# A change to a kernel

A Trainium2 kernel in raw Bass. Each change is traced through the code before it is run; then its result is given, and at the end why.

## The inputs

The reference program's inputs, by name, type and shape:

~~~text
L0_attn_hidden_states: float32 [4, 512, 512]
L0_attn_in_proj_w: float32 [2368, 512]
L0_attn_conv_w: float32 [1280, 1, 4]
L0_attn_conv_b: float32 [1280]
L0_attn_dt_bias: float32 [64]
L0_attn_A_log: float32 [64]
L0_attn_D: float32 [64]
L0_attn_norm_w: float32 [1024]
L0_attn_out_proj_w: float32 [512, 1024]
L0_ffn_SU_ug: float32 [512]
L0_ffn_SU_dp: float32 [2048]
L0_ffn_Wscale_ug: float32 [4096]
L0_ffn_Wscale_dp: float32 [512]
L0_ffn_W_up: float32 [2048, 512]
L0_ffn_W_gate: float32 [2048, 512]
L0_ffn_W_down: float32 [512, 2048]
~~~

## The kernel

This version passes the check below. Parts that the changes do not touch are left out, as marked.

~~~python
from contextlib import ExitStack
import math
import numpy as np
import concourse.bass as bass
from concourse import mybir
F32 = mybir.dt.float32
F32R = mybir.dt.float32r
ALU = mybir.AluOpType
ACT = mybir.ActivationFunctionType
P = 128
BATCH, SEQ, HID = 4, 512, 512
TOK = BATCH * SEQ
NT = TOK // P
KH = HID // P
FF = 2048
CH = 256
NC = FF // CH
FB = FF // P
G = TOK // 512
TPG = 512 // P
INTER, STATE, HEADS, HDIM = 1024, 128, 64, 16
NB = INTER // P
HPB = P // HDIM
NIN = 2 * NB + 3
BI_B, BI_C, BI_DT = 2 * NB, 2 * NB + 1, 2 * NB + 2
NCK = SEQ // P
EPS = 1e-5
C_H, C_I4, C_I2, C_END = 0, P, P + 4 * P, P + 4 * P + HEADS
_c = np.cumsum([0, KH, FB, 1, 1, NB, 40, 10, NB, HID]).tolist()
P_SUG, P_SUD, P_ALOG, P_DTB, P_D, P_CW, P_CB, P_NW, P_WDP, P_END = _c
PASSES = ((0, 0), (0, 1), (1, 0))
def wait(eng, sem, value):
    if isinstance(value, int) and value <= 0:
        return
    eng.wait_ge(sem, value)
def run(steps):
    for _ in steps:
        pass
class Chain:
    def __init__(self, eng, sem, base=0):
        self.eng, self.sem, self.n, self.base = eng, sem, 0, base
    def done(self, ins):
        self.n += 1
        ins.then_inc(self.sem, 1)
    def sync(self):
        wait(self.eng, self.sem, self.base + self.n)
    def step(self, ins):
        self.done(ins)
        self.sync()
def program(nc, x, wug, wsc, wdn, win, wout, cst, par, out):
    ug_s = nc.dram_tensor("ug_split", [NC, P, 2 * KH * 2 * CH], F32, kind="Internal").ap()
    dn_s = nc.dram_tensor("dn_split", [NC, P, 2 * 2 * HID], F32, kind="Internal").ap()
    in_s = nc.dram_tensor("in_split", [NIN + 1, P, 2 * HID], F32, kind="Internal").ap()
    out_s = nc.dram_tensor("out_split", [NB, P, 2 * HID], F32, kind="Internal").ap()
    with ExitStack() as ctx:
        res = ctx.enter_context(nc.sbuf_tensor("res", [P, NT, HID], F32))
        cs = ctx.enter_context(nc.sbuf_tensor("cs", [P, C_END], F32))
        pr = ctx.enter_context(nc.sbuf_tensor("pr", [P, P_END], F32))
        sug = ctx.enter_context(nc.sbuf_tensor("sug", [P, KH], F32))
        sud = ctx.enter_context(nc.sbuf_tensor("sud", [P, FB], F32))
        acol = ctx.enter_context(nc.sbuf_tensor("acol", [P, 1], F32))
        i2r = ctx.enter_context(nc.sbuf_tensor("i2r", [P, HEADS], F32R))
        ones = ctx.enter_context(nc.sbuf_tensor("ones", [P, P], F32))
        banks = [ctx.enter_context(nc.psum_tensor(f"bank{i}", [P, 512], F32)) for i in range(8)]
# ... lines 65 to 70 left out
def store(nc, s, out):
    with ExitStack() as ctx:
        s_out = ctx.enter_context(nc.semaphore("st_out"))
        block = ctx.enter_context(nc.Block())
        @block.sync
        def _(sp):
            sp.dma_start(out.rearrange("(t p) n -> p t n", p=P), s["res"][:]).then_inc(s_out, 16)
            sp.wait_ge(s_out, 16)
def prepare(nc, s, x, wug, wdn, win, wout, cst, par, ug_s, dn_s, in_s, out_s):
    res, cs, pr, banks = s["res"], s["cs"], s["pr"], s["banks"]
    with ExitStack() as ctx:
        def sb(name, shape, dt=F32):
            return ctx.enter_context(nc.sbuf_tensor(name, shape, dt))
        def sem(name):
            return ctx.enter_context(nc.semaphore(name))
# ... lines 86 to 98 left out
        H = cs[:, C_H:C_H + P]
        NP = 7
        STAGES = FB.bit_length() - 1
        QD = FB // 4
        block = ctx.enter_context(nc.Block())
        def stored(eng, piece):
            wait(eng, s_st[piece % 2], 16 * (piece // 2 + 1) if piece >= 0 else 0)
        def ext(i):
            return (win if i < 5 else wout), (in_s if i < 5 else out_s), (i if i < 5 else i - 5)
        def put_ext(sp, i):
            piece = NC + i
            _, dst, at = ext(i)
            sp.dma_start(dst[4 * at:4 * at + 4].rearrange("b p (h n) -> p h b n", h=2),
                         wo[:, piece % 2].bitcast(F32)).then_inc(s_st[piece % 2], 16)
        def down_stored(eng, q):
            piece = NC + NP + q
            par_ = piece % 2
            before = (piece - 2) // 2 + 1 if q < 2 else (NC + NP + 1 - par_) // 2 + 2 * (q // 2)
            wait(eng, s_st[par_], 16 * before)
        @block.sync
        def _(sp):
# ... lines 120 to 130 left out
            for i in range(NP):
                piece = NC + i
                src, _, at = ext(i)
                if i < 2:
                    wait(sp, s_t1, 2 * (NC - 1 + i))
                else:
                    wait(sp, s_clo, i - 1)
                sp.dma_start(raw[:, piece % 2], src[4 * at:4 * at + 4].rearrange("b p n -> p b n")).then_inc(s_raw[piece % 2], 16)
                if i < 2:
                    wait(sp, s_lo, KH * (NC - 1 + i))
                    sp.dma_start(ug_s[NC - 2 + i], wo[:, piece % 2].rearrange("p h k n -> p (h k n)").bitcast(F32)).then_inc(s_st[piece % 2], 16)
                else:
                    put_ext(sp, i - 2)
            for i in (NP - 2, NP - 1):
# ... lines 145 to 158 left out
        def _(pool):
            for c in range(NC):
                wait(pool, s_raw[c % 2], 16 * (c // 2 + 1))
                wait(pool, s_t2, 2 * (c - 1))
                for n, op in enumerate((ALU.add, ALU.subtract)):
                    pool.tensor_tensor(t1[:, c % 2, n::2, :], raw[:, c % 2, 0::2, :], raw[:, c % 2, 1::2, :], op).then_inc(s_t1, 1)
        @block.tensor
        def _(pe):
            pe.wait_ge(s_par, 32)
            for c in range(NC):
                pe.wait_ge(s_t2, 2 * (c + 1))
                for k in range(KH):
                    wait(pe, s_lo, KH * (c - 2) + k + 1)
                    pe.matmul(banks[4 * (c % 2) + k][:], H, t2[:, c % 2, k, :], start=True, stop=True).then_inc(s_mm, 1)
            src = da if STAGES % 2 == 0 else db
            pe.wait_ge(s_bf, 2 * STAGES)
            for j in range(FB):
                if j < 8:
                    pe.wait_ge(s_lo, KH * (NC - 2) + j + 1)
                else:
                    pe.wait_ge(s_dsc, j - 7)
                pe.matmul(banks[j % 8][:], H, src[:, j, :], start=True, stop=True).then_inc(s_dm, 1)
        @block.scalar
        def _(act):
# ... lines 183 to 191 left out
            for i in range(NP):
# ... lines 193 to 195 left out
                for k in range(4):
                    scale = pr[:, P_NW + 4 * (i - 5) + k:P_NW + 4 * (i - 5) + k + 1] if i >= 5 else 1.0
                    act.activation(wo[:, piece % 2, 0, k, :], raw[:, piece % 2, k, :], ACT.Copy,
                                   scale=scale).then_inc(s_chi, 1)
# ... lines 200 to 206 left out
        def _(dve):
            dve.memset(s["ones"][:], 1.0).then_inc(s_c, 1)
            dve.wait_ge(s_par, 32)
            dve.tensor_scalar(s["sug"][:], pr[:, P_SUG:P_SUG + KH], 1.0 / math.sqrt(HID), None, ALU.mult).then_inc(s_c, 1)
            dve.tensor_scalar(s["sud"][:], pr[:, P_SUD:P_SUD + FB], 0.5 / math.sqrt(FF), None, ALU.mult).then_inc(s_c, 1)
            dve.tensor_copy(s["i2r"][:], cs[:, C_I2:C_I2 + HEADS]).then_inc(s_c, 1)
            dve.wait_ge(s_ex, 1)
            dve.tensor_scalar(s["acol"][:], s["acol"][:], -1.0, None, ALU.mult).then_inc(s_c, 1)
            dve.wait_ge(s_c, 5)
            def butterfly(st):
                a, b = (da, db) if st % 2 == 0 else (db, da)
                w = 1 << st
                src = a[:].rearrange("p (u t w) n -> p u t (w n)", t=2, w=w)
                dst = b[:].rearrange("p (u t w) n -> p u t (w n)", t=2, w=w)
                wait(dve, s_bf, 2 * st)
                for t, op in enumerate((ALU.add, ALU.subtract)):
                    dve.tensor_tensor(dst[:, :, t, :], src[:, :, 0, :], src[:, :, 1, :], op).then_inc(s_bf, 1)
# ... lines 224 to 238 left out
            for i in range(NP):
                piece = NC + i
                dve.wait_ge(s_chi, 4 * (i + 1))
                for k in range(4):
                    scale = pr[:, P_NW + 4 * (i - 5) + k:P_NW + 4 * (i - 5) + k + 1] if i >= 5 else 1.0
                    ins = dve.scalar_tensor_tensor(wo[:, piece % 2, 1, k, :], raw[:, piece % 2, k, :], scale,
                                                   wo[:, piece % 2, 0, k, :].bitcast(F32), ALU.mult, ALU.subtract)
# ... lines 246 to 257 left out
def rsqrt(eng, ch, y, v, t, scale=1.0):
    I32 = mybir.dt.int32
    ch.step(eng.tensor_scalar(v, v, scale, EPS, ALU.mult, ALU.add))
    ch.step(eng.tensor_scalar(y.bitcast(I32), v.bitcast(I32), 1, None, ALU.arith_shift_right))
    ch.done(eng.tensor_scalar(v, v, -0.5, None, ALU.mult))
    ch.sync()
    ch.step(eng.tensor_scalar(y.bitcast(I32), y.bitcast(I32), -1.0, float(0x5F3759DF), ALU.mult, ALU.add))
    for _ in range(4):
        ch.step(eng.tensor_tensor(t, y, y, ALU.mult))
        ch.step(eng.tensor_tensor(t, t, v, ALU.mult))
        ch.step(eng.scalar_tensor_tensor(y, t, 1.5, y, ALU.add, ALU.mult))
def normalize(dve, st, mv, xn, tiles, ch, free):
# ... lines 270 to 276 left out
    ch.step(dve.tensor_tensor(d, st[:, :, 1], st[:, :, 4], ALU.subtract))
    ch.done(dve.tensor_scalar(mean, mean, 0.5, None, ALU.mult))
    ch.step(dve.scalar_tensor_tensor(d, d, 0.25, d, ALU.mult, ALU.mult))
    ch.step(dve.scalar_tensor_tensor(var, var, 1.0 / HID, d, ALU.mult, ALU.add))
# ... lines 281 to 285 left out
def ffn(nc, s, tag, ug_s, dn_s, wsc):
    res, cs, banks = s["res"], s["cs"], s["banks"]
    with ExitStack() as ctx:
        def sb(name, shape, dt=F32):
            return ctx.enter_context(nc.sbuf_tensor(f"f{tag}_{name}", shape, dt))
        def sem(name):
            return ctx.enter_context(nc.semaphore(f"f{tag}_{name}"))
# ... lines 293 to 305 left out
        U, D, T = banks[0:4], banks[4:6], banks[6:8]
        block = ctx.enter_context(nc.Block())
        @block.sync
        def _(sp):
            def load(c, p):
                wait(sp, s_d, 16 * (c - 1))
                wait(sp, s_wu[p], 0 if isinstance(c, int) else 32)
                for dst, src, landed in ((wu[p][:].rearrange("p h k n -> p (h k n)").bitcast(F32), ug_s, s_wu),
                                         (sc[p][:], wsc, s_wu),
                                         (wd[p][:].rearrange("p h k n -> p (h k n)").bitcast(F32), dn_s, s_wd)):
                    sp.dma_start(dst, src[bass.ds(c, 1)].rearrange("c p n -> (c p) n")).then_inc(landed[p], 16)
# ... lines 317 to 322 left out
        def _(pe):
            def turn(g):
                for i in range(TPG):
                    t = TPG * g + i
                    pe.wait_ge(s_xn, t + 1)
                    wait(pe, s_xlo, t - 1)
                    for k in range(KH):
                        ins = pe.transpose(T[i % 2][:, k * P:(k + 1) * P], xn[:, i, k * P:(k + 1) * P], cs[:, C_I4:C_I4 + P])
                    ins.then_inc(s_tr, 1)
            def up(n, c2, m):
# ... lines 333 to 337 left out
                for j in range(4):
                    wait(pe, s_sil if j < 2 else s_h, 2 * n - 1 + j % 2)
                    for k in range(KH):
                        for a, b in PASSES:
# ... lines 342 to 344 left out
            def down(n, c2, m):
                g, p = m % 4, m // 4
                if g == 0:
                    pe.wait_ge(s_wd[p], 16 * c2 + 16)
                pe.wait_ge(s_lo, 2 * n + 2)
                for t in range(TPG):
                    wait(pe, s_acc, 4 * n + t - 1)
                    for j in range(2):
                        for a, b in PASSES:
                            ins = pe.matmul(D[t % 2][:], hb[:, m % 2, a, j, t * P:(t + 1) * P], wd[p][:, b, j, :],
                                            start=(j == 0 and (a, b) == PASSES[0]), stop=(j == 1 and (a, b) == PASSES[-1]))
                    ins.then_inc(s_d, 1)
            def body(c2):
                first = isinstance(c2, int)
                for m in range(8):
                    n = 8 * c2 + m
                    up(n, c2, m)
                    if first and m < 3:
                        turn(m + 1)
                    if m:
                        down(n - 1, c2, m - 1)
                    elif not first:
                        down(n - 1, c2 - 1, 7)
            turn(0)
# ... lines 369 to 374 left out
            def turn(g):
                for i in range(TPG):
                    t = TPG * g + i
                    act.wait_ge(s_tr, t + 1)
                    act.copy(xT[:, 0, :, t * P:(t + 1) * P], T[i % 2][:].rearrange("p (k n) -> p k n", k=KH)).then_inc(s_xhi, 1)
# ... lines 380 to 383 left out
                    if m % 4 == 0:
                        act.wait_ge(s_wu[p], 32 * c2 + 32)
                    for j in range(2):
                        act.wait_ge(s_u, 4 * n + j + 1)
                        wait(act, s_h, 2 * n - 1 + j)
                        act.activation(sil[:, j, :], U[j][:], ACT.Silu, scale=sc[p][:, j:j + 1]).then_inc(s_sil, 1)
                    for j in range(2):
                        act.wait_ge(s_h, 2 * n + j + 1)
                        wait(act, s_d, 4 * n - 4)
                        act.copy(hb[:, m % 2, 0, j, :], hf[:, j, :]).then_inc(s_hi, 1)
                    if first and m < 3:
                        turn(m + 1)
            turn(0)
            body(0)
            with act.Fori(1, NC // 2) as c2:
                body(c2)
        @block.vector
        def _(dve):
            own = Chain(dve, s_own)
            def rows(g):
                def free(i):
                    wait(dve, s_tr, TPG * (g - 1) + i + 1)
                    return s_xn
                wait(dve, s_xn, TPG * g)
                run(normalize(dve, st, mv, xn, [res[:, TPG * g + i, :] for i in range(TPG)], own, free))
            def turn(g):
                for i in range(TPG):
                    t = TPG * g + i
                    dve.wait_ge(s_xhi, t + 1)
                    at = slice(t * P, (t + 1) * P)
                    dve.tensor_tensor(xT[:, 1, :, at], T[i % 2][:].rearrange("p (k n) -> p k n", k=KH),
                                      xT[:, 0, :, at].bitcast(F32), ALU.subtract).then_inc(s_xlo, 1)
            def add(n, m):
                for t in range(TPG):
                    dve.wait_ge(s_d, 4 * n + t + 1)
                    r = res[:, TPG * (m % 4) + t, :]
                    dve.tensor_tensor(r, D[t % 2][:], r, ALU.add).then_inc(s_acc, 1)
            def body(c2):
                first = isinstance(c2, int)
                for m in range(8):
                    n, p = 8 * c2 + m, m // 4
                    if first and m < 3:
                        rows(m + 1)
                    if m % 4 == 0:
                        dve.wait_ge(s_wu[p], 32 * c2 + 32)
                    for j in range(2):
                        dve.wait_ge(s_sil, 2 * n + j + 1)
                        dve.wait_ge(s_u, 4 * n + j + 3)
                        wait(dve, s_hi, 2 * n - 1 + j)
                        wait(dve, s_lo, 2 * n - 1 + j)
                        dve.scalar_tensor_tensor(hf[:, j, :], U[2 + j][:], sc[p][:, 2 + j:3 + j], sil[:, j, :],
                                                 ALU.mult, ALU.mult).then_inc(s_h, 1)
                    for j in range(2):
                        dve.wait_ge(s_hi, 2 * n + j + 1)
                        dve.tensor_tensor(hb[:, m % 2, 1, j, :], hf[:, j, :], hb[:, m % 2, 0, j, :].bitcast(F32),
                                          ALU.subtract).then_inc(s_lo, 1)
                    if first and m < 3:
                        turn(m + 1)
                    if not (first and m == 0):
                        add(n - 1, (m - 1) % 8)
            rows(0)
            turn(0)
            body(0)
            with dve.Fori(1, NC // 2) as c2:
                body(c2)
            add(4 * NC - 1, 7)
def mixer(nc, s, in_s, out_s):
    res, cs, pr, banks, i2r, ones = s["res"], s["cs"], s["pr"], s["banks"], s["i2r"], s["ones"]
    RING = 4
    LCONV = 2 + NB
    POOL_M = {0: (2, 3), 1: (2, 3)}
    MIX = (0, 2, 1, 1, 1, 1, 1)
    FIRST = 5
    USES = ([("in", 0, n) for n in range(FIRST, NIN)] + [("in", 1, n) for n in range(FIRST)]
            + [("out", 0, b) for b in range(NB)])
    LEAD = [u for u in USES if u[1]]
    LAST = [u for u in USES if not u[1]]
    with ExitStack() as ctx:
        def sb(name, shape, dt=F32):
            return ctx.enter_context(nc.sbuf_tensor(f"m_{name}", shape, dt))
        def sem(name):
            return ctx.enter_context(nc.semaphore(f"ms_{name}"))
        xn, st, mv = sb("xn", [P, TPG, HID]), sb("st", [P, TPG, 6]), sb("mv", [P, 4, TPG])
        xT = sb("xT", [P, 2, KH, SEQ], F32R)
        ring = [sb(f"w{i}", [P, 2, HID], F32R) for i in range(RING)]
        xr = sb("xr", [P, 2, SEQ + 4])
        cv = sb("cv", [P, 2, SEQ])
        xc, zs = sb("xc", [P, 2, SEQ]), sb("zs", [P, 2, SEQ])
        Bf, Cf = sb("Bf", [P, SEQ]), sb("Cf", [P, SEQ])
        du, de, dw, dl, dtf = (sb(n, [P, SEQ]) for n in ("du", "de", "dw", "dl", "dtf"))
        da = sb("da", [P, SEQ])
        ec = sb("ec", [P, SEQ])
        aS, eS = sb("aS", [P, SEQ], F32R), sb("eS", [P, SEQ], F32R)
        dg = sb("dg", [HEADS, 2, HEADS])
        GT = sb("GT", [P, SEQ])
        Bt = sb("Bt", [P, 3, STATE])
        dd = sb("dd", [P, 6 * HEADS])
        xp = sb("xp", [P, 2, NCK, HPB, 32])
        L = sb("L", [P, 2, 4, SEQ])
        xd = sb("xd", [P, 2, 3, P])
        sta = sb("sta", [P, 2, 3, P])
        ex, z, y = sb("ex", [P, 2, SEQ]), sb("z", [P, 2, SEQ]), sb("y", [P, 2, SEQ])
        yh = sb("yh", [P, NB, 2, SEQ], F32R)
        sq, ss = sb("sq", [P, SEQ]), sb("ss", [P, SEQ])
        rr = sb("rr", [P, 3 * TPG])
        i2x = sb("i2x", [P, INTER], F32R)
        (s_xn, s_tr, s_xhi, s_xlo, s_in, s_os, s_pev, s_raw, s_cv, s_xcv, s_zs, s_u, s_e, s_ln, s_a, s_ah, s_eh,
         s_nu, s_dw, s_dt, s_as, s_ec, s_es, s_dg, s_G, s_B, s_D, s_gt, s_bt, s_dd, s_X, s_xp, s_A, s_sc,
         s_xd, s_mv, s_mp, s_Y, s_S, s_st, s_O, s_E, s_ex, s_y, s_z, s_yf, s_ss, s_yh, s_yl, s_V, s_v,
         s_op, s_fin, s_own, s_po, s_z0) = (sem(n) for n in (
             "xn tr xhi xlo in os pev raw cv xcv zs u e ln a ah eh nu dw dt as ec es dg G B D gt bt dd X xp A sc "
             "xd mv mp Y S st O E ex y z yf ss yh yl V v op fin own po z0").split())
        s_w = [sem(f"w{i}") for i in range(RING)]
        PB, A, Y, X, S, O = banks[0:2], banks[2:4], banks[4], banks[5], banks[6], banks[7]
        OUT = [PB[0], PB[1], S, Y]
        I = cs[:, C_I4:C_I4 + P]
        order = [BI_DT, BI_B, BI_C] + [i for b in range(NB) for i in (NB + b, b)]
        def ck(c):
            return slice(c * P, (c + 1) * P)
        def slot(use):
            return USES.index(use) % RING
        def loaded(q, use, uses):
            count = lambda some: sum(slot(u) == slot(use) for u in some)
            return 16 * (count(LEAD) + count(USES) * q + count(uses[:uses.index(use)]) + 1)
        def used(q, use):
            what, on, n = use
            if what == "in":
                return s_in, NIN * (q + on) + n + 1
            if n < NB - 1:
                return s_os, (NB - 1) * q + n + 1
            return s_op, TPG * (q + 1)
        block = ctx.enter_context(nc.Block())
        def over_sequences(eng, ahead, body):
            ahead(0)
            body(0, USES)
            with eng.Fori(1, BATCH - 1) as q:
                body(q, USES)
            body(BATCH - 1, LAST)
        @block.sync
        def _(sp):
            def load(use):
                what, _, n = use
                src = in_s[order[n]] if what == "in" else out_s[n]
                sp.dma_start(ring[slot(use)][:].rearrange("p h n -> p (h n)").bitcast(F32), src).then_inc(s_w[slot(use)], 16)
            def ahead(q):
                for i, use in enumerate(LEAD):
                    if i >= RING:
                        wait(sp, *used(-1, LEAD[i - RING]))
                    load(use)
            def body(q, uses):
                first = isinstance(q, int) and q == 0
                for use in uses:
                    before = [(q, u) for u in uses[:uses.index(use)] if slot(u) == slot(use)]
                    before = before or [(q - 1, u) for u in USES if slot(u) == slot(use) and (u in LEAD or not first)]
                    if before:
                        wait(sp, *used(*before[-1]))
                    load(use)
            over_sequences(sp, ahead, body)
        @block.tensor
        def _(pe):
            def in_proj(q, n, value):
                at = slot(("in", int(n < FIRST), n))
                w = ring[at][:].rearrange("p h (k m) -> p h k m", k=KH)
                for k in range(KH):
                    for i, (a, b) in enumerate(PASSES):
                        if k == 0 and i == 0:
                            pe.wait_ge(s_w[at], value)
                            pe.wait_ge(s_xlo, TPG * (q + 1))
                            wait(pe, s_pev, NIN * q + n - 1 if n >= 2 else NIN * q)
                        ins = pe.matmul(PB[n % 2][:], w[:, a, k, :], xT[:, b, k, :],
                                        start=(k == 0 and i == 0), stop=(k == KH - 1 and i == 2))
                        if k == KH - 1 and i == 2:
                            ins.then_inc(s_in, 1)
                        yield
            def turn(q):
                for i in range(TPG):
                    pe.wait_ge(s_xn, TPG * q + i + 1)
                    wait(pe, s_xlo, TPG * q + i - 1)
                    wait(pe, s_pev, NIN * q)
                    for k in range(KH):
                        ins = pe.transpose(PB[i % 2][:, ck(k)], xn[:, i, ck(k)], I)
                    ins.then_inc(s_tr, 1)
            def prepare_heads(q):
                pe.wait_ge(s_xcv, LCONV * q + 2)
                wait(pe, s_z, NB * q)
                for c in range(NCK):
                    ins = pe.matmul(O[:, ck(c)], Bf[:, ck(c)], Cf[:, ck(c)], start=True, stop=True)
                ins.then_inc(s_G, 1)
                yield
                pe.wait_ge(s_gt, q + 1)
                for c in range(3):
                    ins = pe.transpose(O[:, ck(c)], Bf[:, ck(c)], I)
                ins.then_inc(s_B, 1)
                yield
                pe.wait_ge(s_dt, q + 1)
                wait(pe, s_ex, NB * q)
                pe.wait_ge(s_dg, q + 1)
                for i in range(2):
                    pe.matmul(X[:, HEADS * (4 + i):HEADS * (5 + i)], ones[0:HEADS, :], dg[:, i, :], start=True, stop=True)
                for c in range(NCK):
                    ins = pe.transpose(X[:, HEADS * c:HEADS * (c + 1)], dtf[0:HEADS, ck(c)], cs[0:HEADS, C_I4:C_I4 + HEADS])
                ins.then_inc(s_D, 1)
            def decays(q, n):
                if n == 0:
                    pe.wait_ge(s_as, q + 1)
                wait(pe, s_sc, 64 * q + n - 1)
                h = n // 8 * HPB + 2 * (n % 4) + n // 4 % 2
                pe.matmul(A[n % 2][:], i2r[:, h:h + 1].to_broadcast([P, P]), aS[:], start=True, stop=True).then_inc(s_A, 1)
            def x_rows(q, b):
                pe.wait_ge(s_xcv, LCONV * q + 2 + b + 1)
                if b == 0:
                    pe.wait_ge(s_dd, q + 1)
                elif b == 1:
                    pe.wait_ge(s_xp, NB * q + 1)
                else:
                    pe.wait_ge(s_ex, NB * q + b - 1)
                for c in range(NCK):
                    ins = pe.transpose(X[:, ck(c)], xc[:, b % 2, ck(c)], I)
                ins.then_inc(s_X, 1)
            def head(q):
                yield from prepare_heads(q)
                yield
                x_rows(q, 0)
                for n in range(8):
                    decays(q, n)
                    yield
            def ahead(q):
                turn(q)
                for use in LEAD:
                    run(in_proj(q, use[2], loaded(q - 1, use, USES) if not isinstance(q, int) or q else
                                16 * (sum(slot(u) == slot(use) for u in LEAD[:LEAD.index(use)]) + 1)))
                run(head(q))
            def body(q, uses):
                def ydiag(qd):
                    b, e = qd // 2, qd % 2
                    if e == 0:
                        wait(pe, s_y, NB * q + b)
                    pe.wait_ge(s_xp, NB * q + b + 1)
                    pe.wait_ge(s_mv, 2 * NB * q + qd + 1)
                    pe.wait_ge(s_mp, 2 * NB * q + qd + 1)
                    for c in range(NCK):
                        for j in range(4):
                            ins = pe.matmul(Y[32 * j:32 * j + 32, ck(c)], xp[:, b % 2, c, 2 * j + e, :], L[:, e, j, ck(c)],
                                            start=(e == 0 and c == 0), stop=(e == 1), skip_group_check=True)
                    ins.then_inc(s_Y, 1)
                def new_states(b):
                    pe.wait_ge(s_xd, 2 * (NB * q + b + 1))
                    if b:
                        pe.wait_ge(s_st, NB * q + b)
                    else:
                        pe.wait_ge(s_bt, q + 1)
                    for c in range(3):
                        ins = pe.matmul(S[:, ck(c)], Bt[:, c, :], xd[:, b % 2, c, :], start=True, stop=True)
                    ins.then_inc(s_S, 1)
                def tail(b):
                    ydiag(2 * b + 1)
                    if b < NB - 1:
                        pe.wait_ge(s_xp, NB * q + b + 2)
                    else:
                        pe.wait_ge(s_ex, NB * q + b)
                    if b == 0:
                        pe.wait_ge(s_es, q + 1)
                    pe.matmul(X[:], i2x[:, ck(b)], eS[:], start=True, stop=True).then_inc(s_E, 1)
                    pe.wait_ge(s_st, NB * q + b + 1)
                    wait(pe, s_z, NB * q + b)
                    if b == 0:
                        wait(pe, s_v, q)
                    for c in range(1, NCK):
                        ins = pe.matmul(O[:, ck(c)], sta[:, b % 2, c - 1, :], Cf[:, ck(c)], start=True, stop=True)
                    ins.then_inc(s_O, 1)
                def fills(i):
                    ins = [u for u in uses if u[0] == "in"]
                    if i >= len(ins):
                        return iter(())
                    return in_proj(q + ins[i][1], ins[i][2], loaded(q, ins[i], uses))
                more = uses is USES
                for b in range(NB):
                    if b:
                        x_rows(q, b)
                    else:
                        wait(pe, s_fin, TPG * q)
                    if b == NB - 1 and more:
                        turn(q + 1)
                    for e in range(2):
                        fill = fills(2 * b + e)
                        n = 8 * b + 4 * e
                        if e == 0 and b:
                            new_states(b - 1)
                        for j in range(2, 6):
                            if 8 <= n + j < 8 * NB:
                                decays(q, n + j)
                            for _ in range(2):
                                next(fill, None)
                        run(fill)
                        if e == 1:
                            ydiag(2 * b)
                        elif b:
                            tail(b - 1)
                run(fills(2 * NB))
                new_states(NB - 1)
                tail(NB - 1)
                run(fills(2 * NB + 1))
                run(fills(2 * NB + 2))
                pe.wait_ge(s_pev, NIN * q + NIN + (FIRST if more else 0))
                pe.wait_ge(s_st, NB * (q + 1))
                pe.wait_ge(s_y, NB * (q + 1))
                following = head(q + 1) if more else iter(())
                for b in range(NB):
                    at = slot(("out", 0, b))
                    pe.wait_ge(s_w[at], loaded(q, ("out", 0, b), uses))
                    pe.wait_ge(s_yl, NB * q + b + 1)
                    if b == NB - 1:
                        pe.wait_ge(s_ss, NB * (q + 1))
                        pe.wait_ge(s_z, NB * (q + 1))
                        if more:
                            pe.wait_ge(s_bt, q + 2)
                        for t in range(TPG):
                            ins = pe.matmul(O[:, t:t + 1], ss[:, ck(t)], ones[:, 0:1], start=True, stop=True)
                        ins.then_inc(s_V, 1)
                    for t in range(TPG):
                        for i, (m, n) in enumerate(PASSES):
                            ins = pe.matmul(OUT[t][:], yh[:, b, m, ck(t)], ring[at][:, n, :],
                                            start=(b == 0 and i == 0), stop=(b == NB - 1 and i == 2))
                        if b == NB - 1:
                            ins.then_inc(s_op, 1)
                    if b < NB - 1:
                        ins.then_inc(s_os, 1)
                        for _ in range(MIX[b]):
                            next(following, None)
                run(following)
            over_sequences(pe, ahead, body)
        @block.scalar
        def _(act):
            def raw(q, n, col):
                at = (1, 2)[n] if n < 2 else 3 + 2 * (n - 2)
                act.wait_ge(s_in, NIN * q + at + 1)
                wait(act, s_cv, LCONV * q + n - 1)
                wait(act, s_xcv, LCONV * q + n - 1)
                act.copy(xr[:, n % 2, 3:3 + SEQ], PB[at % 2][:])
                w = P_CW + 4 * col
                act.activation(cv[:, n % 2, :], PB[at % 2][:], ACT.Identity, scale=pr[:, w + 3:w + 4],
                               bias=pr[:, P_CB + col:P_CB + col + 1]).then_inc(s_pev, 1)
            def conv_silu(q, n, dst):
                act.wait_ge(s_cv, LCONV * q + n + 1)
                act.activation(dst, cv[:, n % 2, :], ACT.Silu).then_inc(s_xcv, 1)
            def x_silu(q, b):
                wait(act, s_X, NB * q + b - 1)
                wait(act, s_y, NB * q + b - 1)
                conv_silu(q, 2 + b, xc[:, b % 2, :])
            def gate(q, b):
                act.wait_ge(s_in, NIN * q + 5 + 2 * b)
                wait(act, s_yf, NB * q + b - 1)
                act.activation(zs[:, b % 2, :], PB[(4 + 2 * b) % 2][:], ACT.Silu).then_inc(s_pev, 1)
            def turn(q):
                for i in range(TPG):
                    act.wait_ge(s_tr, TPG * q + i + 1)
                    wait(act, s_in, NIN * q)
                    act.copy(xT[:, 0, :, ck(i)], PB[i % 2][:].rearrange("p (k n) -> p k n", k=KH)).then_inc(s_xhi, 1)
            def times(q, b):
                act.wait_ge(s_E, NB * q + b + 1)
                wait(act, s_z, NB * q + b - 1)
                act.copy(ex[:, b % 2, :], X[:]).then_inc(s_ex, 1)
            def high(q, b):
                act.wait_ge(s_yf, NB * q + b + 1)
                wait(act, s_op, TPG * q)
                act.copy(yh[:, b, 0, :], y[:, b % 2, :]).then_inc(s_yh, 1)
            def first(q, between):
                act.wait_ge(s_in, NIN * q + 1)
                wait(act, s_dt, q)
                act.activation(du[:], PB[0][:], ACT.Identity, bias=pr[:, P_DTB:P_DTB + 1]).then_inc(s_pev, 1)
                raw(q, 0, NB)
                act.wait_ge(s_nu, q + 1)
                act.activation(de[:], de[:], ACT.Exp).then_inc(s_e, 1)
                raw(q, 1, NB + 1)
                next(between, None)
                act.wait_ge(s_dw, q + 1)
                act.activation(dl[:], dw[:], ACT.Ln).then_inc(s_ln, 1)
                wait(act, s_O, NB * q)
                conv_silu(q, 0, Bf[:])
                raw(q, 2, 0)
                conv_silu(q, 1, Cf[:])
                gate(q, 0)
                act.wait_ge(s_dt, q + 1)
                wait(act, s_as, q)
                act.activation(da[:], dtf[:], ACT.Exp, scale=s["acol"][:, 0:1]).then_inc(s_a, 1)
                act.wait_ge(s_a, q + 1)
                wait(act, s_A, 64 * q)
                act.copy(aS[:], da[:]).then_inc(s_ah, 1)
                x_silu(q, 0)
                act.wait_ge(s_G, q + 1)
                wait(act, s_mp, 2 * NB * q)
                wait(act, s_mv, 2 * NB * q)
                act.copy(GT[:], O[:]).then_inc(s_gt, 1)
                act.wait_ge(s_ec, q + 1)
                wait(act, s_E, NB * q)
                act.copy(eS[:], ec[:]).then_inc(s_eh, 1)
                act.wait_ge(s_B, q + 1)
                act.copy(Bt[:].rearrange("p c n -> p (c n)"), O[:, 0:3 * P]).then_inc(s_bt, 1)
            def ahead(q):
                turn(q)
                first(q, iter(()))
            def body(q, uses):
                more = uses is USES
                def ending():
                    high(q, NB - 2)
                    times(q, NB - 1)
                    yield
                    high(q, NB - 1)
                    yield
                for b in range(NB):
                    if b < NB - 1:
                        raw(q, 3 + b, b + 1)
                    elif more:
                        turn(q + 1)
                    if b >= 2:
# ... lines 799 to 805 left out
                if more:
                    first(q + 1, end)
                run(end)
            over_sequences(act, ahead, body)
        @block.vector
        def _(dve):
# ... lines 812 to 817 left out
            def tiles(q):
                return [res[:, bass.ds(TPG * q + i, 1), :].rearrange("p o n -> p (o n)") for i in range(TPG)]
            def rows(q, own):
                def free(i):
                    wait(dve, s_tr, TPG * (q - 1) + i + 1)
                    return s_xn
                return normalize(dve, st, mv, xn, tiles(q), own, free)
            def turn(q):
                for i in range(TPG):
                    dve.wait_ge(s_xhi, TPG * q + i + 1)
                    dve.tensor_tensor(xT[:, 1, :, ck(i)], PB[i % 2][:].rearrange("p (k n) -> p k n", k=KH),
                                      xT[:, 0, :, ck(i)].bitcast(F32), ALU.subtract).then_inc(s_xlo, 1)
            def conv(q, n, col, own):
                dve.wait_ge(s_pev, NIN * q + ((1, 2)[n] if n < 2 else 3 + 2 * (n - 2)) + 1)
                w = P_CW + 4 * col
                for k in range(3):
                    ins = dve.scalar_tensor_tensor(cv[:, n % 2, :], xr[:, n % 2, k:k + SEQ], pr[:, w + k:w + k + 1],
                                                   cv[:, n % 2, :], ALU.mult, ALU.add)
                    if k < 2:
                        own.step(ins)
                ins.then_inc(s_cv, 1)
            def quad_scans(q, qd):
                for j in range(4):
                    n = 4 * qd + j
                    dve.wait_ge(s_A, 64 * q + n + 1)
                    wait(dve, s_Y, 2 * NB * q + qd - 1)
                    dve.tensor_tensor_scan(L[:, qd % 2, j, :], A[n % 2][:], cs[:, C_I4:C_I4 + SEQ], 0.0,
                                           ALU.mult, ALU.add).then_inc(s_sc, 1)
            def padded(q, b):
                dve.wait_ge(s_X, NB * q + b + 1)
                wait(dve, s_Y, 2 * (NB * q + b - 1))
                xv = X[:].rearrange("p (c j e d) -> p c j e d", c=NCK, j=4, e=2)
                dv = dd[:, 0:NCK * HEADS].rearrange("p (c h) -> p c h", c=NCK)
                pv = xp[:, b % 2].rearrange("p c (j e) m -> p c j e m", e=2)
                for e in range(2):
                    dt = dv[:, :, HPB * b + e:HPB * (b + 1):2].unsqueeze(3).to_broadcast([P, NCK, 4, HDIM])
                    ins = dve.tensor_tensor(pv[:, :, :, e, HDIM * e:HDIM * (e + 1)], xv[:, :, :, e, :], dt, ALU.mult)
                ins.then_inc(s_xp, 1)
            def decayed(q, qd):
                b, e = qd // 2, qd % 2
                dve.wait_ge(s_sc, 64 * q + 4 * qd + 4)
                dve.wait_ge(s_xp, NB * q + b + 1)
                wait(dve, s_S, NB * q + b - 1)
                pv = xp[:, b % 2].rearrange("p c (j e) m -> p c j e m", e=2)[:, 0:3, :, e, HDIM * e:HDIM * (e + 1)]
                last = L[:, e].rearrange("p j (c l) -> p c j l", c=NCK)[:, 0:3, :, P - 1:P].to_broadcast([P, 3, 4, HDIM])
                out = xd[:, b % 2].rearrange("p c (j e d) -> p c j e d", j=4, e=2)[:, :, :, e, :]
                dve.tensor_tensor(out, pv, last, ALU.mult).then_inc(s_xd, 1)
            def times_g(q, qd):
                e = qd % 2
                dve.wait_ge(s_xd, 2 * NB * q + qd + 1)
                for j in range(4):
                    if j not in POOL_M[e]:
                        ins = dve.tensor_tensor(L[:, e, j, :], L[:, e, j, :], GT[:], ALU.mult)
                ins.then_inc(s_mv, 1)
            def even_heads(q, b):
                quad_scans(q, 2 * b)
                padded(q, b)
                decayed(q, 2 * b)
                times_g(q, 2 * b)
            def first(q, own, between):
                dve.wait_ge(s_pev, NIN * q + 1)
                wait(dve, s_es, q)
                dve.scalar_tensor_tensor(de[:], du[:], -1.0, du[:], ALU.mult, ALU.min).then_inc(s_nu, 1)
                conv(q, 0, NB, own)
                next(between, None)
                dve.wait_ge(s_e, q + 1)
                dve.tensor_scalar(dw[:], de[:], 1.0, None, ALU.add).then_inc(s_dw, 1)
                conv(q, 1, NB + 1, own)
                dve.wait_ge(s_dw, q + 1)
                own.step(dve.scalar_tensor_tensor(de[:], dw[:], -1.0, de[:], ALU.add, ALU.subtract))
                wait(dve, s_D, q)
                own.step(dve.reciprocal(dtf[:], dw[:]))
                own.step(dve.tensor_tensor(de[:], de[:], dtf[:], ALU.mult))
                dve.wait_ge(s_ln, q + 1)
                own.step(dve.tensor_tensor(dl[:], dl[:], de[:], ALU.subtract))
                own.step(dve.scalar_tensor_tensor(dl[:], du[:], 0.0, dl[:], ALU.max, ALU.add))
                dve.tensor_scalar(dtf[:], dl[:], 100.0, 0.0, ALU.min, ALU.max).then_inc(s_dt, 1)
                next(between, None)
                dve.wait_ge(s_a, q + 1)
                wait(dve, s_eh, q)
                for c in range(NCK):
                    ins = dve.tensor_tensor_scan(ec[:, ck(c)], da[:, ck(c)], ones[:], 1.0, ALU.mult, ALU.mult)
                ins.then_inc(s_ec, 1)
                dve.wait_ge(s_ah, q + 1)
                own.step(dve.tensor_tensor(aS[HEADS:P, :], da[HEADS:P, :], aS[HEADS:P, :].bitcast(F32), ALU.subtract))
                dve.memset(aS[:, 0:SEQ:P].bitcast(F32), 0.0).then_inc(s_as, 1)
                dve.wait_ge(s_ec, q + 1)
                for i in range(2):
                    at = (i + 2) * P - 1
                    ins = dve.tensor_scalar(dg[:, i, :], cs[0:HEADS, C_I2:C_I2 + HEADS], ec[0:HEADS, at:at + 1], None, ALU.mult)
                ins.then_inc(s_dg, 1)
                conv(q, 2, 0, own)
                next(between, None)
                dve.wait_ge(s_eh, q + 1)
                dve.tensor_tensor(eS[HEADS:P, :], ec[HEADS:P, :], eS[HEADS:P, :].bitcast(F32), ALU.subtract).then_inc(s_es, 1)
                dve.wait_ge(s_D, q + 1)
                wait(dve, s_st, NB * q)
                dve.tensor_copy(dd[:], X[:, 0:6 * HEADS]).then_inc(s_dd, 1)
                dve.wait_ge(s_gt, q + 1)
                dve.wait_ge(s_dd, q + 1)
                even_heads(q, 0)
                quad_scans(q, 1)
                run(between)
            def ahead(q):
                own = Chain(dve, s_own)
                run(rows(q, own))
                turn(q)
                first(q, own, iter(()))
                counts["ahead"] = own.n
            def body(q, uses):
                more = uses is USES
                own = Chain(dve, s_own, counts["ahead"] + counts.get("turn", 0) * q)
                def states(b):
                    dve.wait_ge(s_S, NB * q + b + 1)
                    wait(dve, s_O, NB * q + b - 1)
                    own.step(dve.tensor_copy(sta[:, b % 2, 0, :], S[:, ck(0)]))
                    for i in range(2):
                        at = HEADS * (4 + i) + HPB * b
                        decay = dd[:, at:at + HPB].unsqueeze(2).to_broadcast([P, HPB, HDIM])
                        own.step(dve.tensor_tensor(sta[:, b % 2, i + 1, :].rearrange("p (h d) -> p h d", h=HPB),
                                                   sta[:, b % 2, i, :].rearrange("p (h d) -> p h d", h=HPB), decay, ALU.mult))
                        ins = dve.tensor_tensor(sta[:, b % 2, i + 1, :], S[:, ck(i + 1)], sta[:, b % 2, i + 1, :], ALU.add)
                        if i == 0:
                            own.step(ins)
                    ins.then_inc(s_st, 1)
                def within(b):
                    dve.wait_ge(s_Y, 2 * (NB * q + b + 1))
                    wait(dve, s_ss, NB * q + b - 1)
                    wait(dve, s_yh, NB * q + b - 1)
                    wait(dve, s_yl, NB * q + b - 1)
                    dve.scalar_tensor_tensor(y[:, b % 2, :], xc[:, b % 2, :], pr[:, P_D + b:P_D + b + 1], Y[:],
                                             ALU.mult, ALU.add).then_inc(s_y, 1)
                def carried(b):
                    wait(dve, s_yf, NB * q + b - 1)
                    dve.wait_ge(s_O, NB * q + b + 1)
                    dve.wait_ge(s_ex, NB * q + b + 1)
                    dve.tensor_tensor(z[:, b % 2, P:SEQ], O[:, P:SEQ], ex[:, b % 2, P:SEQ], ALU.mult).then_inc(s_z, 1)
                def ending():
                    states(NB - 1)
                    yield
                    within(NB - 1)
                    carried(NB - 1)
                    yield
                    yield
                    dve.wait_ge(s_V, q + 1)
                    dve.tensor_copy(rr[:, 0:TPG], O[:, 0:TPG]).then_inc(s_v, 1)
                    dve.wait_ge(s_v, q + 1)
                    rsqrt(dve, own, rr[:, TPG:2 * TPG], rr[:, 0:TPG], rr[:, 2 * TPG:3 * TPG], 1.0 / INTER)
                    for t, tile in enumerate(tiles(q)):
                        dve.wait_ge(s_op, TPG * q + t + 1)
                        dve.scalar_tensor_tensor(tile, OUT[t][:], rr[:, TPG + t:TPG + t + 1], tile,
                                                 ALU.mult, ALU.add).then_inc(s_fin, 1)
                    yield
                following = rows(q + 1, own) if more else iter(())
                for b in range(NB):
                    if b == NB - 1 and more:
                        turn(q + 1)
                    if b:
                        even_heads(q, b)
                    if b:
                        states(b - 1)
                        within(b - 1)
                    if b:
                        quad_scans(q, 2 * b + 1)
                    decayed(q, 2 * b + 1)
                    times_g(q, 2 * b + 1)
                    if b < NB - 1:
                        conv(q, 3 + b, b + 1, own)
                    if b:
                        carried(b - 1)
                    if b in (3, 4, 5):
                        next(following, None)
                end = ending()
                if more:
                    first(q + 1, own, end)
                run(end)
                counts.setdefault("turn", own.n)
            over_sequences(dve, ahead, body)
        @block.gpsimd
        def _(pool):
            def times_g(q, qd):
                e = qd % 2
                if qd == 0:
                    pool.wait_ge(s_gt, q + 1)
                pool.wait_ge(s_xd, 2 * NB * q + qd + 1)
                for j in POOL_M[e]:
                    ins = pool.tensor_tensor(L[:, e, j, :], L[:, e, j, :], GT[:], ALU.mult)
                ins.then_inc(s_mp, 1)
            def body(q, uses):
                own = Chain(pool, s_po, (2 * NB - 1) * q)
                def combine(b):
# ... lines 1009 to 1015 left out
                    if b == 0:
                        wait(pool, s_V, q)
                        pool.tensor_tensor(ss[:], v, v, ALU.mult).then_inc(s_ss, 1)
                    else:
                        own.step(pool.tensor_tensor(sq[:], v, v, ALU.mult))
                        pool.tensor_tensor(ss[:], ss[:], sq[:], ALU.add).then_inc(s_ss, 1)
                def low(b):
                    pool.wait_ge(s_yh, NB * q + b + 1)
                    pool.tensor_tensor(yh[:, b, 1, :], y[:, b % 2, :], yh[:, b, 0, :].bitcast(F32), ALU.subtract).then_inc(s_yl, 1)
# ... lines 1025 to 1038 left out
def kernel(**inputs):
    import concourse.bacc as _bacc
    from concourse.bass_utils import run_bass_kernel_spmd as _run
    I = {k.split("_", 1)[1]: np.asarray(v) for k, v in inputs.items()}
    f = np.float32
    def cols(v):
        return np.ascontiguousarray(v.reshape(-1, P).T)
    def rows(wT):
        K, N = wT.shape
        return wT.reshape(K // P, P, N).transpose(1, 0, 2).reshape(P, -1)
# ... lines 1049 to 1061 left out
    cst = np.concatenate([had, np.tile(eye, (1, 4)), np.tile(np.eye(HEADS, dtype=f), (2, 1))], 1)
    par = np.concatenate([
        cols(I["ffn_SU_ug"]), cols(I["ffn_SU_dp"]),
        np.tile(I["attn_A_log"], 2)[:, None], np.tile(I["attn_dt_bias"], 2)[:, None],
# ... lines 1066 to 1071 left out
    args = [nc.dram_tensor(k, v.shape, F32, kind="ExternalInput").ap() for k, v in arrays.items()]
    args.append(nc.dram_tensor("out", (TOK, HID), F32, kind="ExternalOutput").ap())
# ... lines 1074 to 1077 left out
~~~

## The check

Each version is built for the chip and then run in the instruction-level simulator with its race detector on. The run must end, and the outputs must be finite and agree with the reference within bounds. A version can fail by a data race, a semaphore race, a deadlock, NaN or inf, wrong values, a read of memory that it has not written, or a refusal by the build. The simulator fills memory that was never written with NaN and refuses most reads of bytes that still belong to an earlier tile.

## Change 1, to the kernel above

~~~diff
--- before.py
+++ after.py
@@ -452,7 +452,7 @@
     RING = 4
     LCONV = 2 + NB
     POOL_M = {0: (2, 3), 1: (2, 3)}
-    MIX = (0, 2, 1, 1, 1, 1, 1)
+    MIX = (7, 11, 14, 16, 17, 19, 21, 23, 25)
     FIRST = 5
     USES = ([("in", 0, n) for n in range(FIRST, NIN)] + [("in", 1, n) for n in range(FIRST)]
             + [("out", 0, b) for b in range(NB)])
@@ -604,7 +604,7 @@
                 yield from prepare_heads(q)
                 yield
                 x_rows(q, 0)
-                for n in range(8):
+                for n in range(6):
                     decays(q, n)
                     yield
             def ahead(q):
@@ -670,8 +670,12 @@
                         if e == 0 and b:
                             new_states(b - 1)
                         for j in range(2, 6):
-                            if 8 <= n + j < 8 * NB:
-                                decays(q, n + j)
+                            if n == 0:
+                                due = 2 + j if j >= 4 else None
+                            else:
+                                due = n + j if 8 <= n + j < 8 * NB else None
+                            if due:
+                                decays(q, due)
                             for _ in range(2):
                                 next(fill, None)
                         run(fill)
@@ -692,7 +696,7 @@
                     at = slot(("out", 0, b))
                     pe.wait_ge(s_w[at], loaded(q, ("out", 0, b), uses))
                     pe.wait_ge(s_yl, NB * q + b + 1)
-                    if b == NB - 1:
+                    if b == NB - 2:
                         pe.wait_ge(s_ss, NB * (q + 1))
                         pe.wait_ge(s_z, NB * (q + 1))
                         if more:
@@ -706,9 +710,9 @@
                                             start=(b == 0 and i == 0), stop=(b == NB - 1 and i == 2))
                         if b == NB - 1:
                             ins.then_inc(s_op, 1)
-                    if b < NB - 1:
-                        ins.then_inc(s_os, 1)
-                        for _ in range(MIX[b]):
+                        elif t == TPG - 1:
+                            ins.then_inc(s_os, 1)
+                        if TPG * b + t in MIX:
                             next(following, None)
                 run(following)
             over_sequences(pe, ahead, body)
@@ -916,8 +920,8 @@
                 dve.wait_ge(s_gt, q + 1)
                 dve.wait_ge(s_dd, q + 1)
                 even_heads(q, 0)
+                run(between)
                 quad_scans(q, 1)
-                run(between)
             def ahead(q):
                 own = Chain(dve, s_own)
                 run(rows(q, own))
~~~

### Trace

**Step 1, the hunks.**
- `MIX` becomes nine positions, matched against `TPG * b + t` in the output projection on PE.
- `head` issues decays 0..5 instead of 0..7. These touch banks A[0] and A[1], `s_A` and the `s_sc` wait.
- In `body`, the slot n == 0 issues `due = 2 + j` for j = 4, 5.
- The `s_V` matmuls (read `ss`, write O columns 0..3) move from b = 7 to b = 6.
- `s_os` moves into the t loop through `elif t == TPG - 1`, and the generator is advanced inside that loop.
- On DVE, `run(between)` moves ahead of `quad_scans(q, 1)`.

**Step 2, does each decay occur once and in order?** `head` gives 0,1,2,3,4,5. At b=0, e=0 (n=0), j=2,3 give None, j=4 gives 6 and j=5 gives 7. At n=4, j=2,3 give 6 and 7, rejected by `8 <= n + j`; j=4,5 give 8, 9. At n=8 come 10..13. At n=60, j=2,3 give 62, 63, and 64, 65 are refused. That is 64 per sequence, rising, so `64 * q + n + 1` on DVE still names the right matmul. The falsy test `if due` never meets zero, since the smallest value is 6.

**Step 3, generator steps against MIX.** `head` stops after G, after B, after D, after x_rows plus decay 0, then after decays 1..5: nine stops. The positions give:
- 7 (b=1, t=3): G
- 11 (b=2, t=3): B
- 14 (b=3, t=2): D
- 16 (b=4, t=0): x_rows and decay 0
- 17, 19: decays 1, 2
- 21, 23: decays 3, 4
- 25 (b=6, t=1): decay 5

The final `run(following)` issues nothing more. In the last body `following` is empty.

**Step 4, can PE and DVE block each other on the scans?** Write r = q + 1. DVE in `first(r)` runs `even_heads(r, 0)`, whose scans need decays 0..3, then `padded` needs `s_X` from position 16. Only then does it run the rest of `between`, which waits for `s_V` and for `s_op`. PE must reach b=7 without any scan of quad 1. Decay 4 waits for `s_sc` 64r+3; decay 5 waits for 64r+4. Scans 0..3 supply exactly four. Decay 6 would need 64r+5, scan 4, which now stands after `between`; it was moved to `body`, so PE passes b=7 and increments `s_op` four times. DVE does its four `s_fin`. PE in body(r) opens with `wait(pe, s_fin, TPG * q)`, now met, and issues decays 6 and 7 while DVE scans 4 and 5. No cycle there.

**Step 5, the fills before decay 6.** Ahead of decay 6 stand four matmuls of in_proj(r, 5). They wait for `s_w`, `s_xlo` 4(r+1) and `s_pev` NIN*r+4. PE already waited for `s_pev` `NIN * q + NIN + FIRST` before the output projection. The weight sits at USES index 0, slot 0; its predecessor is index 24, out block 5, released by `s_os`. SP can load it. For r = 0, `s_pev` 4 is the third `raw` on ACT, which needs `s_cv` 1 and `s_xcv` 1, both given before DVE reaches quad 1. In_proj 5 writes PB[1], free by that count. This closes for the prologue as well: `between` is empty and scans 4, 5 wait for A 5, 6, already issued.

**Step 6, is V at b=6 reachable?** It waits for `s_ss` 8(q+1), `s_z` 8(q+1) and `s_bt` q+2.
- `s_z`: G at position 7 already waits for it through `wait(pe, s_z, NB * q)` with r.
- `s_bt`: ACT needs `s_G` (position 7), `s_ec` and `s_B` (position 11), all before 24. `s_ec` on DVE follows `s_a` and needs no later PE work.
- `s_ss`: combine(7) follows y and z of block 7. Its body is partly left out. Printed, only b == 0 waits on `s_V`, for the older count q. `low(7)` needs ACT `high(7)`, which waits for `s_yf` 8, so combine(7) should come before it rather than depend on b=7.

ACT runs `high(7)` in `run(end)` after `first`, which requires G and B but nothing from b=6 on. PE's `s_yl` wait at b=7 is therefore met.

**Step 7, bank O around V.** Is any G or B write left after V that would erase columns 0..3 before DVE copies them? Positions 7 and 11 precede 24; position 25 touches only A[1]. The next writer is `tail(0)`, behind `wait(pe, s_v, q)`. ACT's read of O for `Bt` ended before V by `s_bt`; DVE's read of O for `z` by `s_z`. The DVE copy waits for `s_V`. During b=6 and 7 PE writes OUT banks 0, 1, 6, 4 and bank 3, so no bank is shared with the copy. `ss` is next overwritten at combine(0), after `wait(pool, s_V, q)`.

**Step 8, the split accumulation groups.** The groups of OUT[t] now have other matmuls between t values. G and B use bank 7, D and x_rows bank 5, decays banks 2, 3. The Trainium skill's PSUM page says `first_mm` clears bits only in the bank it writes, so the partial sums in 0, 1, 6, 4 keep theirs. `start` and `stop` are unchanged.

**Step 9, readiness of the interleaved pieces.** D at 14 needs `s_dt`, `s_dg`, `s_ex` 8r; `dg` follows `ec` on DVE, with no need of D. x_rows at 16 needs `s_dd`, which needs `s_D` and `s_eh`; `s_eh` follows `s_gt`, from G. Decay 0 needs `s_as`, before `s_dg` in program order. Decay 2 at 19 needs one scan, whose inputs exist. Reuse of A: decay 4 waits for scan 2, the last reader of A[0]; decay 5 for scan 3; decay 6 for scan 4; decay 7 for scan 5.

**Step 10, semaphores and Chain counts.** `s_os` is attached once per b < 7 to the t=3, last-pass matmul, before any `next`; `ins` cannot be the generator's own. The TensorE page has matmuls finishing in program order, so it still covers all reads of `ring[at]`. `s_op` stays four. On DVE, `quad_scans` uses no `own`, so moving it past rsqrt leaves the order of `s_own` increments and `counts` as it was.

**Step 11, memory freed early?** ACT overwrites `aS` after `s_A` 64r, which now includes decays 6, 7 of the older sequence. L[1] is written by scan 4 after `s_Y` 16r, hence after the older readers. `rr` is rewritten after `s_V` of the next sequence, which PE issues after its `s_fin` wait. For b=0, `decayed(q, 1)` waits for `s_sc` 8, still after quad 1.

**Step 12, weighing.** No fault was found. The riskiest new access is V into bank O at b=6, closed by `pe.wait_ge(s_bt, q + 2)` with B at position 11. The riskiest wait is DVE on `s_op` before quad 1, closed by moving decays 6 and 7 after the `s_fin` wait. The residual doubt is the pool order in the left-out lines. The forecast is that the version passes.

Verdict before the run: it passes the check (chance of passing: 91 in 100).

### Result

The version passed the check.

## Why change 1 passed

A near version deadlocked:

~~~text
DeadlockException: Deadlock detected!
simulate(): machine quiescent with 13 timeline(s) still parked — deadlock:
  Core 0: PE waits for DVE, DVE waits for PE.
  The program has branches, so an instruction said to be still to come may never run.
  Core 0: PE is stuck at I-4823 (Matmult, kernel.py:591): ms_sc (Sem170) is 68 and must be >= 69. DVE I-8618 (TensorScalarPtr, kernel.py:844) would add 1, but comes 5 instructions after I-8609, where DVE is stuck; 123 more instructions would add to it.
[cut]
~~~

From that version to this one:

~~~diff
--- before.py
+++ after.py
@@ -453,5 +453,5 @@
     LCONV = 2 + NB
     POOL_M = {0: (2, 3), 1: (2, 3)}
-    MIX = (7, 11, 14, 16, 17, 19, 21, 23, 25, 27, 29)
+    MIX = (7, 11, 14, 16, 17, 19, 21, 23, 25)
     FIRST = 5
     USES = ([("in", 0, n) for n in range(FIRST, NIN)] + [("in", 1, n) for n in range(FIRST)]
@@ -605,5 +605,5 @@
                 yield
                 x_rows(q, 0)
-                for n in range(8):
+                for n in range(6):
                     decays(q, n)
                     yield
@@ -671,6 +671,10 @@
                             new_states(b - 1)
                         for j in range(2, 6):
-                            if 8 <= n + j < 8 * NB:
-                                decays(q, n + j)
+                            if n == 0:
+                                due = 2 + j if j >= 4 else None
+                            else:
+                                due = n + j if 8 <= n + j < 8 * NB else None
+                            if due:
+                                decays(q, due)
                             for _ in range(2):
                                 next(fill, None)
~~~

The easiest place to break is the cycle between PE's output projection and DVE's `first(q + 1, own, end)`. There `run(between)` now waits for `s_op` before `quad_scans(q, 1)`.

PE increments `s_op` only at b = 7. Before that it may issue only decays whose `s_sc` count the four scans of quad 0 can meet. `decays` waits for 64q + n - 1: decay 5 needs four scans, decay 6 needs five. `for n in range(6)` stops at that limit. Decays 6 and 7 are issued in `body` through `due = 2 + j`, behind `wait(pe, s_fin, TPG * q)`, which DVE meets before its fifth scan.

The near version kept `range(8)` and put positions 27 and 29 in `MIX`. Position 27 is b = 6, t = 3, and it issues decay 6 of sequence 1. That is the message's wait: `ms_sc` is 68 and must reach 69 = 64 + 5. The missing increment, DVE I-8618, comes after I-8609, where DVE is stuck, likely on the first `s_op` wait; the message does not name that semaphore.

The rule comes from the code's waits: PE must not wait, ahead of its `s_op` increments, for a scan that DVE places behind them. The message confirms the cycle.

The trace in hindsight. The forecast was right. Step 4 decided it: with scans 0..3 only, decay 5's count of 64r+4 is met while decay 6 "would need 64r+5, scan 4", which now stands behind `between`. For r = 1 that is the 69 in the near version's message. Step 3's nine stops recount correctly. Step 6 rested partly on left-out lines: the order of `combine(7)` in the pool body and the place of the `s_yf` increment. The pass settles in the simulator that the `s_ss` wait at b = 6 is met, and that no race was reported on bank O or on `ss`. Behaviour on a chip is not run.

To carry over. When a consumer's scans are moved behind a wait on another engine's final output, count how many lookahead producers that engine issues before that output, and check that each one's buffer-reuse wait can be met by the scans still in front.
